# A change to a kernel

A Trainium2 kernel in raw Bass. Each change is traced through the code before it is run; then its result is given, and at the end why.

## The inputs

From the reference program:

~~~python
kernel_name = 'mk_adj_ffn_d2_adj_r2_2b304d'
~~~

The reference program's inputs, by name, type and shape:

~~~text
x: float32 [8192, 128]
adj: int32 [8192, 8192]
L0_gnn_W: float32 [128, 128]
L0_gnn_a: float32 [256, 1]
L0_ffn_W_gat: float32 [128, 16]
L0_ffn_att_src: float32 [4, 4]
L0_ffn_att_dst: float32 [4, 4]
L0_ffn_b_gat: float32 [16]
L0_ffn_ln_gamma: float32 [16]
L0_ffn_ln_beta: float32 [16]
L0_ffn_W1: float32 [4, 128, 256]
L0_ffn_b1: float32 [4, 256]
L0_ffn_W2: float32 [4, 256, 128]
L0_ffn_b2: float32 [4, 128]
L0_ffn_edge_index: int32 [2, 524288]
L1_gnn_W1: float32 [128, 128]
L1_gnn_b1: float32 [128]
L1_gnn_W2: float32 [128, 128]
L1_gnn_Ww: float32 [1, 128]
L1_gnn_bw: float32 [1]
L1_ffn_router_w: float32 [8, 128]
L1_ffn_w1: float32 [8, 341, 128]
L1_ffn_w2: float32 [8, 128, 341]
L1_ffn_w3: float32 [8, 341, 128]
~~~

## The kernel

This version passes the check below. Parts that the changes do not touch are left out, as marked.

~~~python
import math
from contextlib import ExitStack
import concourse.bass as bass
from concourse import mybir
ALU = mybir.AluOpType
ACT = mybir.ActivationFunctionType
AX = mybir.AxisListType
F32 = mybir.dt.float32
BF16 = mybir.dt.bfloat16
I32 = mybir.dt.int32
U16 = mybir.dt.uint16
U8 = mybir.dt.uint8
FP8 = mybir.dt.float8e4
P = 128
# ... lines 15 to 23 left out
class Chain:
    def __init__(self, eng, sem):
        self.eng, self.sem, self.n = eng, sem, 0
    def __call__(self, ins):
        self.n += 1
        ins.then_inc(self.sem, 1)
        self.eng.wait_ge(self.sem, self.n)
class Phase:
# ... lines 32 to 41 left out
    def sbuf(self, name, shape, dtype=F32):
        return self.stack.enter_context(self.nc.sbuf_tensor(f"{self.tag}_{name}", shape, dtype))
    def psum(self, name, shape, dtype=F32):
        return self.stack.enter_context(self.nc.psum_tensor(f"{self.tag}_{name}", shape, dtype))
    def sem(self, name):
        sem = self.nc.alloc_semaphore(f"{self.tag}_{name}")
        self.taken.append(sem.num)
        return sem
    def sems(self, *names):
        return [self.sem(n) for n in names]
def norm_whole(nc, dve, step, X, Y, work, small, rsqrt_ready, sqrt_done, width):
    T = X.shape[1]
    mean, var, rstd = small[:, 0, :], small[:, 1, :], small[:, 2, :]
    step(nc.vector.tensor_reduce(mean, X[:], AX.X, ALU.add))
    step(nc.vector.tensor_scalar(mean, mean, 1.0 / width, None, ALU.mult))
    step(nc.vector.tensor_tensor(Y[:], X[:], mean.unsqueeze(2).to_broadcast([P, T, width]), ALU.subtract))
    step(nc.vector.tensor_tensor(work, Y[:], Y[:], ALU.mult))
    step(nc.vector.tensor_reduce(var, work, AX.X, ALU.add))
    step(nc.vector.tensor_scalar(var, var, 1.0 / width, EPS, ALU.mult, ALU.add))
    nc.vector.tensor_copy(rstd, var).then_inc(rsqrt_ready, 1)
    dve.wait_ge(sqrt_done, 1)
    step(nc.vector.reciprocal(rstd, var))
    step(nc.vector.tensor_tensor(Y[:], Y[:], rstd.unsqueeze(2).to_broadcast([P, T, width]), ALU.mult))
def make_identity(nc, ident):
    with Phase(nc, "id") as ph:
        zeroed, made = ph.sems("zeroed", "made")
        with nc.Block() as block:
            @block.gpsimd
            def _(pool):
                nc.gpsimd.memset(ident[:], 0.0).then_inc(zeroed, 1)
                pool.wait_ge(zeroed, 1)
# ... lines 73 to 79 stand in the diff
    Q = 4
    QT = T // Q
    HE = W_gat.shape[1]
    NH, NE = att_src.shape
    with Phase(nc, "pj1") as ph:
        Y = ph.sbuf("Y", [P, T, D])
        E = ph.sbuf("E", [P, T, D])
        Wg = ph.sbuf("Wg", [P, HE])
        att = ph.sbuf("att", [P, 2, HE])
        rows = ph.sbuf("rows", [P, T, HE + 2 * NH])
        prod = ph.sbuf("prod", [P, T, HE])
        small = ph.sbuf("small", [P, 4, T])
        st6 = ph.sbuf("st6", [P, T, 6])
# ... lines 93 to 98 stand in the diff
            return slice(q * QT, (q + 1) * QT)
        with nc.Block() as block:
            @block.sync
            def _(sp):
                xv = x.rearrange("(t p) d -> p t d", p=P)
                for q in range(Q):
                    sp.dma_start(Y[:, quarter(q), :], xv[:, quarter(q), :]).then_inc(x_in[q], 16)
                sp.dma_start(Wg[:], W_gat).then_inc(w_in, 16)
                for k, v in enumerate((att_src, att_dst)):
                    sp.dma_start(att[:, k, :], v.rearrange("(o h) e -> o (h e)", o=1).to_broadcast([P, HE])).then_inc(w_in, 16)
                sp.wait_ge(tab_ok, 1)
                sp.dma_start(tab.rearrange("(t p) c -> p t c", p=P), rows[:]).then_inc(tab_out, 16)
                sp.wait_ge(tab_out, 16)
            @block.vector
            def _(dve):
                step = Chain(dve, dve_step)
                def statistics(q):
                    qs = quarter(q)
                    dve.wait_ge(exp_ok, q + 1)
                    step(nc.vector.tensor_scalar(E[:, qs, :], E[:, qs, :], 1.0, -1.0, ALU.min, ALU.add))
                    step(nc.vector.scalar_tensor_tensor(out=X[:, qs, :], in0=X[:, qs, :], scalar=0.0, in1=E[:, qs, :], op0=ALU.max, op1=ALU.add))
                    dve.wait_ge(x_in[q], 16)
                    step(nc.vector.tensor_tensor(X[:, qs, :], X[:, qs, :], Y[:, qs, :], ALU.add))
                    for t in range(q * QT, (q + 1) * QT):
                        ins = nc.vector.bn_stats(st6[:, t, :], X[:, t, :])
                    step(ins)
                    step(nc.vector.tensor_tensor(shift[:, qs], st6[:, qs, 1], st6[:, qs, 4], ALU.subtract))
                    step(nc.vector.tensor_tensor(shift[:, qs], shift[:, qs], shift[:, qs], ALU.mult))
                    step(nc.vector.tensor_tensor(var[:, qs], st6[:, qs, 2], st6[:, qs, 5], ALU.add))
                    step(nc.vector.scalar_tensor_tensor(out=var[:, qs], in0=shift[:, qs], scalar=D / 4.0, in1=var[:, qs], op0=ALU.mult, op1=ALU.add))
                    step(nc.vector.tensor_scalar(var[:, qs], var[:, qs], 1.0 / D, EPS, ALU.mult, ALU.add))
                    dve.sem_inc(var_ok, 1)
                    step(nc.vector.tensor_tensor(mean[:, qs], st6[:, qs, 1], st6[:, qs, 4], ALU.add))
                def scales(q):
                    qs = quarter(q)
                    dve.wait_ge(sqrt_ok, q + 1)
# ... lines 135 to 140 stand in the diff
                dve.wait_ge(h_ok, 1)
                hrow = PS[:, 4:6, :].rearrange("p b c -> p (b c)")
                nc.vector.tensor_copy(rows[:, :, 0:HE], hrow.rearrange("p (t c) -> p t c", t=T))
                dve.wait_ge(w_in, 48)
                for k in range(2):
                    step(nc.vector.tensor_tensor(prod[:], hrow.rearrange("p (t c) -> p t c", t=T),
                                                 att[:, k, :].unsqueeze(1).to_broadcast([P, T, HE]), ALU.mult))
                    step(nc.vector.tensor_reduce(rows[:, :, HE + k * NH:HE + (k + 1) * NH],
                                                 prod[:].rearrange("p t (h e) -> p t h e", h=NH), AX.X, ALU.add))
                dve.sem_inc(tab_ok, 1)
# ... lines 151 to 156 stand in the diff
                    nc.scalar.activation(rstd[:, quarter(q)], var[:, quarter(q)], ACT.Sqrt).then_inc(sqrt_ok, 1)
                    act.wait_ge(rstd_ok, q + 1)
                    for t in range(q * QT, (q + 1) * QT):
                        ins = nc.scalar.activation(Y[:, t, :], X[:, t, :], ACT.Identity, bias=shift[:, t:t + 1], scale=rstd[:, t:t + 1])
                        if t % 4 == 3:
                            ins.then_inc(y_ok, 1)
                    for g in range(q * QT // 4, (q + 1) * QT // 4):
                        act.wait_ge(xt_ok, g + 1)
                        nc.scalar.copy(XT[:, 4 * g:4 * g + 4, :], PS[:, g % 4, :].rearrange("p (t d) -> p t d", t=4)).then_inc(xt_out, 1)
            @block.tensor
            def _(pe):
                pe.wait_ge(w_in, 48)
                def project(g):
                    pe.wait_ge(xt_out, g + 1)
                    for t in range(4 * g, 4 * g + 4):
                        o = t * HE
                        ins = nc.tensor.matmul(PS[:, 4 + o // BANK, o % BANK:o % BANK + HE], XT[:, t, :], Wg[:], start=True, stop=True)
                    return ins
                for g in range(G):
                    pe.wait_ge(y_ok, g + 1)
                    if g >= 4:
                        pe.wait_ge(xt_out, g - 3)
                    for k in range(4):
                        ins = nc.tensor.transpose(PS[:, g % 4, k * P:(k + 1) * P], Y[:, 4 * g + k, :], ident[:])
                    ins.then_inc(xt_ok, 1)
# ... lines 182 to 192 left out
def sort_and_project(nc, ident, edge_index, N, rec, plan, self_idx, self_rec, ctl, endi, cont, repeat, runs,
                     x, W, a, H, stored_rows, WD, srow, scol, dcol, low, levels):
# ... lines 195 to 198 left out
    LMAX = rec.shape[0] // P
# ... lines 200 to 204 left out
    T, D = H.shape[1], H.shape[2]
    G = T // 4
    assert T * D == 2 * CE and CE >= 4 * 4 * D
    with Phase(nc, "sort") as ph:
# ... lines 209 to 214 left out
        before = ph.sbuf("before", [P, P])
# ... lines 216 to 221 left out
        with Phase(nc, "pack") as pk:
            scratch = H[:].rearrange("p t d -> p (t d)").bitcast(I32)
# ... lines 224 to 241 left out
            HX = offB[:].bitcast(F32)[:, 0:16 * D].rearrange("p (b t d) -> p b t d", b=4, t=4)
            HG, XT = [HX[:, k] for k in range(2)], [HX[:, 2 + k] for k in range(2)]
# ... lines 244 to 264 left out
            x_in = [pk.sem(f"x_in{k}") for k in range(4)]
            h_out = [pk.sem(f"h_out{k}") for k in range(2)]
# ... lines 267 to 271 left out
            with nc.Block() as block:
                @block.sync
                def _(sp):
# ... lines 275 to 285 left out
                    rv = rec.rearrange("(p a t) c -> a p (t c)", p=P, a=4)
# ... lines 287 to 321 left out
                def _(dve):
# ... lines 323 to 334 left out
                    step(nc.vector.tensor_tensor(WD[:, 0:D], Wt, Wlast, ALU.subtract))
                    step(nc.vector.tensor_copy(WD[:, D:D + 1], ident[:, D - 1:D]))
# ... lines 337 to 388 left out
                    for k in range(CE.bit_length() - 1):
# ... lines 390 to 396 left out
                        if k == 5:
                            dve.wait_ge(d_ok, G)
                            both_scores = SC[:, 0:2 * T].rearrange("p (t k) -> p t k", k=2)
                            step(nc.vector.tensor_copy(scol[:], both_scores[:, :, 0]))
                            dve.sem_inc(scol_ok, 1)
                            step(nc.vector.tensor_copy(dcol[:], both_scores[:, :, 1]))
                            step(nc.vector.tensor_reduce(ext[:, 0:1], dcol[:], AX.X, ALU.max))
                            step(nc.vector.tensor_reduce(ext[:, 1:2], dcol[:], AX.X, ALU.min))
# ... lines 405 to 411 left out
                        elif k == 7:
                            dve.wait_ge(all_ok, 1)
                            step(nc.vector.tensor_copy(ext[:], MS[:, P:P + 2]))
                            step(nc.vector.tensor_scalar(low[:], ext[:, 0:1], -REACH, None, ALU.add))
# ... lines 416 to 418 left out
                            step(nc.vector.tensor_copy(levels[:], lev[:]))
# ... lines 420 to 443 left out
                    step(nc.vector.tensor_copy(ctl[0:1, 1:2], scri[0:1, 1:2]))
                    step(nc.vector.tensor_scalar(ctl[0:1, 2:3], scri[0:1, 1:2], -1.0, float(LMAX // CHUNK), ALU.mult, ALU.add))
# ... lines 446 to 448 left out
                    step(nc.vector.tensor_scalar(ctl[0:1, 0:1], scri[0:1, 2:3], (2 * GC).bit_length() - 1, None, ALU.arith_shift_right))
# ... lines 450 to 452 left out
                    step(nc.vector.tensor_scalar(ctl[0:1, 3:4], scri[0:1, 3:4], GC.bit_length() - 1, None, ALU.arith_shift_right))
                @block.scalar
                def _(act):
# ... lines 456 to 474 left out
                    for g in range(G + 1):
# ... lines 476 to 484 left out
                        if g:
# ... lines 486 to 488 left out
                            nc.scalar.copy(XT[(g - 1) % 2], TP[:, (g - 1) % 2, :].rearrange("p (t d) -> p t d", t=4)).then_inc(t_out, 1)
# ... lines 490 to 492 left out
                    act.dma_start(srow[0:N, :].rearrange("(t p) o -> t (p o)", p=P), srows).then_inc(s_out, 16)
                    act.dma_start(srow[N:, :].rearrange("(t p) o -> t (p o)", p=P), srows[0:4, :]).then_inc(s_out, 16)
# ... lines 495 to 502 left out
                def _(pe):
# ... lines 504 to 508 left out
                    def scores(g):
                        pe.wait_ge(t_out, g + 1)
                        for t in range(4):
                            u = 4 * g + t
                            ins = nc.tensor.matmul(SC[:, 2 * u:2 * u + 2], XT[g % 2][:, t, :], wa[:], start=True, stop=True)
# ... lines 514 to 525 left out
                    nc.tensor.transpose(ST[0:T, 0:P], scol[:], ident[:]).then_inc(s_turned, 1)
# ... lines 527 to 535 left out
        with Phase(nc, "count") as pc:
# ... lines 537 to 553 left out
            with nc.Block() as block:
# ... lines 555 to 565 left out
                def _(dve):
                    groups = dve.value_load(ctl[0:1, 0:1], min_val=1, max_val=CE // (2 * GC))
                    same_groups = dve.value_load(ctl[0:1, 3:4], min_val=1, max_val=HC // GC)
# ... lines 569 to 598 left out
                def _(pe):
                    groups = pe.value_load(ctl[0:1, 0:1], min_val=1, max_val=CE // (2 * GC))
                    same_groups = pe.value_load(ctl[0:1, 3:4], min_val=1, max_val=HC // GC)
# ... lines 602 to 620 left out
        with Phase(nc, "place") as pp:
# ... lines 622 to 625 left out
            dcol = [pp.sbuf(f"dcol{k}", [P, GC]) for k in range(2)]
# ... lines 627 to 646 left out
            with nc.Block() as block:
                @block.gpsimd
                def _(pool):
                    for f in range(2, NF):
                        pool.indirect_dma_start(rec, bass.IndirectOffsetOnAxis(ap=self_idx[:, f:f + 1], axis=0),
# ... lines 652 to 654 left out
                def _(sp):
                    sp.dma_start(H[:], stored_rows).then_inc(rows_in, 16)
                    for h in range(2):
                        cols = slice(h * HC, (h + 1) * HC + 2 * GC * h)
                        sp.wait_ge(plan_ok, h + 1)
                        sp.dma_start(plan[:, cols, :], recs[:, cols, :]).then_inc(plan_out, 16)
# ... lines 661 to 663 left out
                def _(dve):
                    groups = dve.value_load(ctl[0:1, 0:1], min_val=1, max_val=CE // (2 * GC))
# ... lines 666 to 680 left out
                    def offsets(g, b):
                        cols = bass.ds(g * GC, GC)
                        nc.vector.tensor_copy(dcol[b][:], dstF[:, cols]).then_inc(col_ok, 1)
                        nc.vector.tensor_tensor(OF[b][:], value[:, 0:NF, :], offB[:, cols].unsqueeze(1).to_broadcast([P, NF, GC]),
                                                ALU.is_equal).then_inc(off_ok, 1)
                    def picks(at, b, looks, hits_done, picks_done):
# ... lines 687 to 692 left out
                        nc.vector.tensor_tensor(pos[:, bass.ds(at, GC)], sel[:, b, :], rank[:, b, :], ALU.add).then_inc(placed, 1)
                    parts(0, 0)
                    offsets(0, 0)
                    with dve.Fori(0, groups) as i:
                        for b in range(2):
# ... lines 698 to 704 left out
                            for c in range(GC):
                                nc.vector.scalar_tensor_tensor(
                                    out=hit[:, c, :], in0=DD[b][:, c * P:(c + 1) * P], scalar=dcol[b][:, c:c + 1], in1=before[:],
# ... lines 708 to 712 left out
                    end(nc.vector.memset(H[:, :, D - 1], 1.0))
# ... lines 714 to 721 left out
                def _(act):
                    groups = act.value_load(ctl[0:1, 0:1], min_val=1, max_val=CE // (2 * GC))
# ... lines 724 to 739 left out
                def _(pe):
                    groups = pe.value_load(ctl[0:1, 0:1], min_val=1, max_val=CE // (2 * GC))
# ... lines 742 to 781 left out
def scatter_records(nc, pool, ph, rec, plan, self_idx, self_rec, ctl):
    HC = 8
    GROUP = 2 * HC
    LAST = rec.shape[0] - 1
    SELF = 16
    ahead = ph.sbuf("ahead", [P, GROUP, 3], I32)
    part = [ph.sbuf(f"part{h}", [P, HC, 3], I32) for h in range(2)]
    ahead_in, copied, passed = ph.sem("ahead_in"), ph.sem("part_copied"), ph.sem("scat_passed")
    scat = [ph.sem(f"scat{h}") for h in range(2)]
    groups = pool.value_load(ctl[0:1, 0:1], min_val=1, max_val=(plan.shape[1] - GROUP) // GROUP)
    pool.dma_start(ahead[:], plan[:, 0:GROUP, :]).then_inc(ahead_in, 16)
    for f in range(2):
        pool.indirect_dma_start(rec, bass.IndirectOffsetOnAxis(ap=self_idx[:, f:f + 1], axis=0),
                                self_rec[:, f, :], None).then_inc(scat[f], 16)
    with pool.Fori(0, groups) as i:
        pool.wait_ge(ahead_in, i * 16 + 16)
        pool.sem_inc(passed, 1)
        for h in range(2):
            pool.wait_ge(scat[h], i * (16 * HC) + SELF)
            pool.sem_inc(passed, 1)
            nc.gpsimd.tensor_copy(part[h][:], ahead[:, h * HC:(h + 1) * HC, :]).then_inc(copied, 1)
            pool.wait_ge(copied, 2 * i + h + 1)
            pool.sem_inc(passed, 1)
            if h:
                pool.dma_start(ahead[:], plan[:, bass.ds((i + 1) * GROUP, GROUP), :]).then_inc(ahead_in, 16)
            for c in range(HC):
                pool.indirect_dma_start(rec, bass.IndirectOffsetOnAxis(ap=part[h][:, c, 2:3], axis=0),
                                        part[h][:, c, 0:2], None, bounds_check=LAST, oob_is_err=False).then_inc(scat[h], 16)
    scattered = pool.snap(groups * (16 * HC) + SELF)
    loaded = pool.snap(groups * 16 + 16)
    for h in range(2):
        pool.wait_ge(scat[h], scattered)
        pool.sem_inc(passed, 1)
    pool.wait_ge(ahead_in, loaded)
    pool.sem_inc(passed, 1)
# ... lines 817 to 821 left out
    T = score.shape[1]
# ... lines 823 to 834 left out
def gate_nodes(nc, ident, rec, tab, runs, ctl, endi, cont, repeat, b_gat, ln_gamma, ln_beta, gates, XT, W1, b1, W2, b2, y, YB, y_in):
    N, TW = tab.shape
    NE = gates.shape[1]
    HE = b_gat.shape[0]
# ... lines 839 to 842 left out
    LMAX = rec.shape[0] // P
# ... lines 844 to 846 left out
    rv = rec.rearrange("(p t) c -> p t c", p=P)
    nv = runs.rearrange("(p t) c -> p t c", p=P)
    D, HID = W1.shape[1], W1.shape[2]
# ... lines 850 to 856 left out
    with Phase(nc, "gat") as ph:
# ... lines 858 to 860 left out
        after = ph.sbuf("after", [P, 2], I32)
        with Phase(nc, "runs") as pr:
# ... lines 863 to 880 left out
            passed = pr.sem("passed")
            rc_in = [pr.sem(f"rc_in{k}") for k in range(2)]
            gt_in = [pr.sem(f"gt_in{k}") for k in range(2)]
            rn_out = [pr.sem(f"rn_out{k}") for k in range(2)]
# ... lines 885 to 899 left out
            y_out = [pr.sem(f"y_out{e}") for e in range(NE)]
            def flat(x):
                return x.rearrange("p h c -> p (h c)")
            with nc.Block() as block:
                @block.sync
                def _(sp):
                    pairs = sp.value_load(ctl[0:1, 1:2], min_val=pairs_min, max_val=LMAX // (2 * CK) - 1)
# ... lines 907 to 928 left out
                def _(pool):
                    pairs = pool.value_load(ctl[0:1, 1:2], min_val=pairs_min, max_val=LMAX // (2 * CK) - 1)
                    pool.wait_ge(firsti_ok, 1)
                    for b in range(2):
                        pool.indirect_dma_start(firstg[:, b, :], None, tab, bass.IndirectOffsetOnAxis(ap=firsti[:], axis=0)).then_inc(gt_in[b], 16)
                    with pool.Fori(0, pairs) as i:
                        for b in range(2):
# ... lines 936 to 939 left out
                            for c in range(CK):
                                pool.indirect_dma_start(GT[b][:, c, :], None, tab,
                                                        bass.IndirectOffsetOnAxis(ap=RC[b][:, c, 1:2], axis=0)).then_inc(gt_in[b], 16)
                @block.vector
                def _(dve):
                    pairs = dve.value_load(ctl[0:1, 1:2], min_val=pairs_min, max_val=LMAX // (2 * CK) - 1)
# ... lines 946 to 1016 left out
                def _(act):
                    pairs = act.value_load(ctl[0:1, 1:2], min_val=pairs_min, max_val=LMAX // (2 * CK) - 1)
# ... lines 1019 to 1067 left out
                def _(pe):
                    def hidden(g, e):
                        for k in range(K):
# ... lines 1071 to 1073 left out
                            nc.tensor.matmul(HP[:, e % 2 * K + k, :], up[:, e, k * P:(k + 1) * P], XT[:, bass.ds(g * GQ, GQ), :],
# ... lines 1075 to 1100 left out
        with Phase(nc, "carry") as pc:
# ... lines 1102 to 1134 left out
            Q = 4
            QF = NF // Q
            same_in, par_in, carried, node_ok, node_exp, var_ok, sqrt_ok, top_ok, top_exp, gates_ok, gates_out = pc.sems(
                "same_in", "par_in", "carried", "node_ok", "node_exp", "var_ok", "sqrt_ok", "top_ok", "top_exp", "gates_ok", "gates_out")
            run_in = [pc.sem(f"run_in{q}") for q in range(Q)]
            dve_step, ends_ok, turned_ok, ex_ok, exp_ok, handed_ok, back_ok, spread_ok, placed, counted = pc.sems(
                "dve_step", "ends_ok", "turned_ok", "ex_ok", "exp_ok", "handed_ok", "back_ok", "spread_ok", "placed", "counted")
            with nc.Block() as block:
                @block.vector
                def _(dve):
# ... lines 1145 to 1219 left out
                    for q in range(Q):
# ... lines 1221 to 1236 left out
                def _(act):
# ... lines 1238 to 1241 left out
                    for q in range(Q):
# ... lines 1243 to 1263 left out
                @block.sync
                def _(sp):
                    sp.dma_start(lastrow[:], tab[N - 1:N, :].to_broadcast([P, TW])).then_inc(same_in, 16)
                    sp.dma_start(owna[:], tab.rearrange("(p f) c -> p f c", p=P)[:, :, HE + NH:TW]).then_inc(same_in, 16)
                    for k, v in enumerate((b_gat, ln_gamma, ln_beta)):
                        sp.dma_start(par[:, k, :], v.rearrange("(o c) -> o c", o=1).to_broadcast([P, HE])).then_inc(par_in, 16)
                    for j in range(len(YB)):
                        sp.dma_start(YB[j][:], y[1 + j * NE:1 + (j + 1) * NE].rearrange("e p c -> p e c")).then_inc(y_in[j], 16)
                    sp.wait_ge(gates_ok, 1)
                    sp.dma_start(gates.rearrange("(p f) e -> p f e", p=P), sc[:]).then_inc(gates_out, 16)
                    sp.wait_ge(gates_out, 16)
                @block.gpsimd
                def _(pool):
                    nc.gpsimd.iota(count[:], pattern=[[1, P]], base=0, channel_multiplier=0,
                                   allow_small_or_imprecise_dtypes=True).then_inc(counted, 1)
                    for f in range(NF):
                        pool.indirect_dma_start(RE[:, f, :], None, runs, bass.IndirectOffsetOnAxis(ap=endi[:, f:f + 1], axis=0)).then_inc(run_in[f // QF], 16)
                    for q in range(Q):
                        pool.wait_ge(run_in[q], 16 * QF)
MOST_LEVELS = 1 << 18
class LoopSteps:
    def __init__(self, eng, sem, base=0):
        self.eng, self.sem, self.base, self.n = eng, sem, base, 0
    def __call__(self, ins):
        self.n += 1
        ins.then_inc(self.sem, 1)
# ... lines 1290 to 1296 stand in the diff
    D1 = D + 1
    RT = 4
    R = RT * P
    NB = N // R
    JB = CW // P
    C = T // JB
    LAG = 4
    LIFT = 1
    PROJECT = 4
    NBUF = 4
    NAT = 4
    V = T // 2
    VC = JB // 2
    ON_ACT = (3, 5, 7)
    assert C % NBUF == 0 and C % NAT == 0 and V % 8 == 0 and LAG <= VC
    def copies(v):
        act = (v + 1) // 8 * len(ON_ACT) + sum(k <= v % 8 for k in ON_ACT) if (v + 1) % 8 else (v + 1) // 8 * len(ON_ACT)
        return act, v + 1 - act
    def copier(v):
        return 0 if v % 8 in ON_ACT else 1
    PER_BLOCK = copies(V - 1)
    with Phase(nc, "at0") as ph:
        AD = [ph.sbuf(f"adj{b}", [P, RT, CW], I32) for b in range(NBUF)]
        AT = [ph.sbuf(f"turned{b}", [P, JB, R], U8) for b in range(NAT)]
        RL = [ph.sbuf(f"rl{b}", [P, 2, R]) for b in range(NBUF)]
        PT = [ph.sbuf(f"pt{b}", [P, 2, R]) for b in range(NBUF)]
        flat = ph.sbuf("flat", [P, T])
        fe = ph.sbuf("fe", [P, 2, T])
        steep = ph.sbuf("steep", [P, T])
        ev = ph.sbuf("ev", [P, T])
        qs = ph.sbuf("qs", [P, R])
        qraw = ph.sbuf("qraw", [P, R])
# ... lines 1329 to 1339 stand in the diff
        OUT = ph.psum("out", [P, R])
        RES = ph.psum("resp", [P, 2, 2, 256])
        start_ok, sum_ok, sum_out, mean_ok, mean_out, dve_step, passed = ph.sems(
            "start_ok", "sum_ok", "sum_out", "mean_ok", "mean_out", "dve_step", "passed")
        turned, relud, made, mult, agg_out, projected, res_out, ev_ok, exp_ok, q_ok, q_out = ph.sems(
            "turned", "relud", "made", "mult", "agg_out", "projected", "res_out", "ev_ok", "exp_ok", "q_ok", "q_out")
        h_ok, low_ok, s_in = ph.sems("h_ok", "low_ok", "s_in")
        copied = [ph.sem("copied_act"), ph.sem("copied_dve")]
        in_b = [ph.sem(f"in{b}") for b in range(NBUF)]
        stored = [ph.sem(f"stored{b}") for b in range(NAT)]
        adj_t = adj.rearrange("(q t p) (c w) -> q c t p w", p=P, t=RT, w=CW)
        bits = [AD[b][:].rearrange("p t w -> p (t w)").bitcast(FP8).rearrange("p (t w k) -> p t w k", t=RT, k=4) for b in range(NBUF)]
        START, AT_LEVEL, IN_BODY = 2, 8, 9
        def nested(eng, level_start, body, level_end):
            n = eng.value_load(levels[0:1, 0:1], min_val=1, max_val=MOST_LEVELS)
            with eng.Fori(0, n) as l:
                if level_start is not None:
                    level_start(l)
                with eng.Fori(0, NB) as i:
                    body(l, i, l * NB + i, l * (NB + 1) + i)
                if level_end is not None:
                    level_end(l)
            return n
        with nc.Block() as block:
            @block.gpsimd
            def _(pool):
                beside(pool, ph)
            @block.sync
            def _(sp):
                def row(i):
                    return srow[bass.ds(i * R, R), :].rearrange("(o c) k -> o (c k)", o=1).to_broadcast([P, R])
                def load(i, q, c):
                    sp.wait_ge(turned, q * V + (c + 1) * VC)
                    sp.sem_inc(passed, 1)
                    for t in range(RT):
                        sp.dma_start(AD[c % NBUF][:, t, :], adj_t[i, c, t]).then_inc(in_b[c % NBUF], 16)
                def body(l, i, following):
# ... lines 1377 to 1385 left out
                n = sp.value_load(levels[0:1, 0:1], min_val=1, max_val=MOST_LEVELS)
                with sp.Fori(0, n) as l:
# ... lines 1388 to 1390 left out
                    with sp.Fori(0, NB - 1) as i:
                        body(l, i, i + 1)
                    body(l, NB - 1, 0)
            @block.scalar
            def _(act):
                def level_start(l):
# ... lines 1397 to 1414 left out
                def store(i, q, c):
                    for x in range(2):
                        act.wait_ge(copied[x], q * PER_BLOCK[x] + copies((c + 1) * VC - 1)[x] + 1)
                    act.dma_start(adjT[i, :, c * JB:(c + 1) * JB, :], AT[c % NAT][:]).then_inc(stored[c % NAT], 16)
# ... lines 1419 to 1422 left out
                def body(l, i, q, e):
# ... lines 1424 to 1438 left out
                n = nested(act, level_start, body, lambda l: lift(l * NB + NB, l * (NB + 1) + NB))
# ... lines 1440 to 1444 left out
            def _(dve):
                def level_start(l):
                    step = LoopSteps(dve, dve_step, START + l * (AT_LEVEL + (NB + 1) * IN_BODY))
                    step.now(nc.vector.tensor_scalar(ev[:], dcol[:], low[:, 0:1], REACH, ALU.subtract, ALU.min))
# ... lines 1449 to 1452 left out
                    step.now(nc.vector.tensor_scalar(enough[:, RT:], scol[:], low[:, 0:1], STEEP, ALU.add, ALU.is_ge))
                    step(nc.vector.tensor_scalar(enough[:, RT:], enough[:, RT:], 0.5 * math.exp(0.99 * STEEP), 5e-7, ALU.mult, ALU.max))
                    dve.wait_ge(exp_ok, l + 1)
                    step.now(nc.vector.tensor_tensor(H[:], H[:], flat[:].unsqueeze(2).to_broadcast([P, T, D]), ALU.mult))
                    dve.sem_inc(h_ok, 1)
                    dve.wait_ge(s_in, l * (16 * (NB + 1)) + 16)
                    step.now(nc.vector.tensor_scalar(qraw[:], qs[:], low[:, 0:1], STEEP, ALU.add, ALU.min))
                    dve.sem_inc(q_ok, 1)
                    dve.sem_inc(passed, 1)
                def finish(step, e, rows):
# ... lines 1463 to 1467 left out
                    step.now(nc.vector.tensor_tensor(st[:, 0, :], st[:, 0, :], todo[:, rows], ALU.mult))
                    step(nc.vector.tensor_tensor(todo[:, rows], todo[:, rows], st[:, 0, :], ALU.subtract))
                    step.now(nc.vector.reciprocal(st[:, 2, :], st[:, 1, :]))
                    step.now(nc.vector.tensor_tensor(st[:, 2, :], st[:, 2, :], st[:, 0, :], ALU.mult))
                    step.now(nc.vector.tensor_tensor(res[:, :, 0:D], res[:, :, 0:D], st[:, 2, :].unsqueeze(2).to_broadcast([P, RT, D]), ALU.mult))
                    step.now(nc.vector.tensor_tensor(prop[:, rows, :], prop[:, rows, :], res[:, :, 0:D], ALU.add))
# ... lines 1474 to 1486 left out
                def body(l, i, q, e):
                    step = LoopSteps(dve, dve_step, START + AT_LEVEL + l * (AT_LEVEL + (NB + 1) * IN_BODY) + i * IN_BODY)
                    for v in range(V):
# ... lines 1490 to 1495 left out
                        if v == PROJECT + 3:
                            finish(step, e, bass.ds(i * RT, RT))
                        if v == V // 2:
                            dve.wait_ge(q_out, e + 1)
                            dve.wait_ge(s_in, e * 16 + 32)
                            nc.vector.tensor_scalar(qraw[:], qs[:], low[:, 0:1], STEEP, ALU.add, ALU.min).then_inc(q_ok, 1)
                    assert step.n == IN_BODY, step.n
                def level_end(l):
                    step = LoopSteps(dve, dve_step, START + AT_LEVEL + l * (AT_LEVEL + (NB + 1) * IN_BODY) + NB * IN_BODY)
                    finish(step, l * (NB + 1) + NB, slice(T, T + RT))
                    nc.vector.tensor_scalar(low[:], low[:], -REACH, None, ALU.add).then_inc(low_ok, 1)
                    dve.wait_ge(low_ok, l + 1)
                nc.vector.memset(one[:], 1.0)
                nc.vector.memset(less[:], -1.0)
                nc.vector.memset(OUT[:], 0.0)
                dve.sem_inc(q_ok, 1)
                nc.vector.memset(enough[:, 0:RT], 0.0)
                nc.vector.tensor_scalar(identS[:], ident[:], 1.0 / BYTE_ONE, None, ALU.mult).then_inc(start_ok, 1)
                dve.sem_inc(made, NBUF)
                dve.sem_inc(res_out, 1)
                nc.vector.memset(fe[:], 0.0)
                step = LoopSteps(dve, dve_step)
                step(nc.vector.memset(todo[:], 1.0))
                step.now(nc.vector.memset(prop[:], 0.0))
                dve.wait_ge(sum_ok, 1)
                nc.vector.tensor_scalar(agg[:, 0:P], OUT[:, 0:P], 1.0 / N, None, ALU.mult).then_inc(sum_out, 1)
                dve.wait_ge(mean_ok, 1)
# ... lines 1523 to 1531 stand in the diff
                    c = v // VC
                    if v % VC == 0:
                        pe.wait_ge(in_b[c % NBUF], q * (64 * C // NBUF) + 64 * (c // NBUF) + 64)
                    x = copier((v - 2) % V)
                    pe.wait_ge(copied[x], q * PER_BLOCK[x] + (copies(v - 2)[x] if v >= 2 else copies(V + v - 2)[x] - PER_BLOCK[x]) + 1)
                def turn(v):
                    c = v // VC
                    for k in range(2):
                        for t in range(RT):
                            o = (2 * v + k) % JB * P
                            ins = nc.tensor.matmul(TP[v % 2][:, k, t * P:(t + 1) * P], bits[c % NBUF][:, t, o:o + P, 0], identS[:], start=True, stop=True)
                    ins.then_inc(turned, 1)
                def multiply(q, e, v):
                    if v == 0:
                        pe.wait_ge(agg_out, e + 1)
                    pe.wait_ge(made, q * V + v + 1 + NBUF)
                    for k in range(2):
                        u = 2 * v + k
                        ins = nc.tensor.matmul(OUT[:], H[:, u, :], PT[v % NBUF][:, k, :], start=(u == 0), stop=(u == T - 1))
                    ins.then_inc(mult, 1)
                def project(e):
                    pe.wait_ge(agg_out, e + 1)
                    pe.wait_ge(res_out, e + 1)
                    for t in range(RT):
                        ins = nc.tensor.matmul(RES[:, t // 2, t % 2, 0:D1], agg[:, t * P:(t + 1) * P], WD[:], start=True, stop=True)
                    ins.then_inc(projected, 1)
                def body(l, i, q, e):
# ... lines 1559 to 1568 left out
                for k in range(T):
                    ins = nc.tensor.matmul(OUT[:, 0:P], H[:, k, :], one[:], start=(k == 0), stop=(k == T - 1))
                ins.then_inc(sum_ok, 1)
                pe.wait_ge(sum_out, 1)
                nc.tensor.matmul(RES[:, 0, 0, 0:D], agg[:, 0:P], WD[:, 0:D], start=True, stop=True).then_inc(mean_ok, 1)
# ... lines 1574 to 1582 left out
                nested(pe, lambda l: (pe.wait_ge(h_ok, l + 1), pe.sem_inc(passed, 1)), body, lambda l: project(l * (NB + 1) + NB))
def attend_route(nc, ident, adjT, X, F, row_w, dcol, low, levels, router_w, slots, tiles):
    T, D = F.shape[1], F.shape[2]
    N = T * P
    D1 = D + 1
    QT = adjT.shape[3] // P
# ... lines 1589 to 1599 left out
    with Phase(nc, "at1") as ph:
# ... lines 1601 to 1604 left out
        todo = ph.sbuf("todo", [P, T])
# ... lines 1606 to 1646 left out
        table_step = ph.sem("table_step")
        dest_ok, sent, all_sent, rw_in, r_ok, r_out, made, pool_step, count_ok, zeroed = ph.sems(
            "dest_ok", "sent", "all_sent", "rw_in", "r_ok", "r_out", "made", "pool_step", "count_ok", "zeroed")
        in_b = [ph.sem(f"in{b}") for b in range(NBUF)]
        scat = [ph.sem(f"scat{g}") for g in range(GB)]
# ... lines 1652 to 1655 left out
        def nested(eng, level_start, body):
            n = eng.value_load(levels[0:1, 0:1], min_val=1, max_val=MOST_LEVELS)
            with eng.Fori(0, n) as l:
                if level_start is not None:
                    level_start(l)
                with eng.Fori(0, NQ // GB) as i:
                    body(l, i, l * (NQ // GB) + i)
        with nc.Block() as block:
            @block.sync
            def _(sp):
                def body(l, i, q):
                    for g in range(GB):
                        for c in range(C):
# ... lines 1669 to 1671 left out
                            sp.dma_start(MB[c % NBUF][:], adjT[i * GB + g, :, c * JB:(c + 1) * JB, :]).then_inc(in_b[c % NBUF], 16)
# ... lines 1673 to 1675 left out
                nested(sp, None, body)
# ... lines 1677 to 1683 left out
            def _(pool):
# ... lines 1685 to 1700 left out
                def body(l, i, q):
# ... lines 1702 to 1712 left out
                nested(pool, None, body)
                pool.sem_inc(all_sent, 1)
            @block.tensor
            def _(pe):
# ... lines 1717 to 1764 left out
                n = pe.value_load(levels[0:1, 0:1], min_val=1, max_val=MOST_LEVELS)
# ... lines 1766 to 1776 left out
            def _(act):
                def level_start(l):
# ... lines 1779 to 1783 left out
                def body(l, i, q):
# ... lines 1785 to 1795 left out
                nested(act, level_start, body)
            @block.vector
            def _(dve):
                def level_start(l):
                    step = LoopSteps(dve, dve_step, START + l * (AT_LEVEL + NQ // GB * IN_BODY))
                    step.now(nc.vector.tensor_scalar(ev[:], dcol[:], low[:, 0:1], LEVEL, ALU.subtract, ALU.min))
                    step.now(nc.vector.tensor_scalar(low[:], low[:], -LEVEL, None, ALU.add))
# ... lines 1803 to 1834 left out
                def finish(step, i, q, g, x):
# ... lines 1836 to 1842 left out
                    step(nc.vector.scalar_tensor_tensor(out=st[:, 0:1], in0=total, scalar=0.5, in1=todo[:, t], op0=ALU.is_gt, op1=ALU.mult))
# ... lines 1844 to 1846 left out
                    nc.vector.tensor_tensor(todo[:, t], todo[:, t], st[:, 0:1], ALU.subtract)
# ... lines 1848 to 1855 left out
                def route(step, i, q, g):
                    b = q * GB + g
                    mean, var, rstd, odd = (small[:, k, :] for k in range(4))
# ... lines 1859 to 1871 left out
                    step.now(nc.vector.tensor_tensor(mean, st6[:, :, 1], st6[:, :, 4], ALU.add))
                    step.now(nc.vector.tensor_scalar(mean, mean, 0.5, None, ALU.mult))
# ... lines 1874 to 1877 left out
                    for x in range(QT):
                        ins = nc.vector.tensor_scalar(Y[g][0][:, x, 0:D], line(x), mean[:, x:x + 1], rstd[:, x:x + 1], ALU.subtract, ALU.mult)
# ... lines 1880 to 1918 left out
                def body(l, i, q):
# ... lines 1920 to 1948 left out
                step(nc.vector.memset(todo[:], -0.5))
                step.now(nc.vector.tensor_scalar(neg_w[:], row_w[:], -1.0, None, ALU.mult))
                dve.wait_ge(made, 1)
                nested(dve, level_start, body)
# ... lines 1953 to 1955 left out
def experts(nc, tag, X, XT, G, hidden, up, down, gate=None, b1=None, b2=None, gates=None, out=None):
    T, D = X.shape[1], X.shape[2]
# ... lines 1958 to 1964 left out
    with Phase(nc, tag) as ph:
# ... lines 1966 to 1974 left out
        gates_in = ph.sem("gates_in")
        n_in = 0 if gate is not None else NE * K + 1
        with nc.Block() as block:
# ... lines 1978 to 1991 left out
            def _(pe):
                def hidden_part(g, e, k):
# ... lines 1994 to 1997 left out
                    for s, w in enumerate([up] if gate is None else [up, gate]):
                        ins = nc.tensor.matmul(HP[0:n, u % 2, s, :], w[:, e, o:o + n], XT[:, bass.ds(g * GT, GT), :], start=True, stop=True)
# ... lines 2000 to 2070 left out
def experts_routed(nc, ident, X, F, hidden, weights, slots, tiles, y, out):
    T, D = X.shape[1], X.shape[2]
    N = T * P
# ... lines 2074 to 2076 left out
    QT = 16
# ... lines 2078 to 2084 left out
    with Phase(nc, "ex1") as ph:
# ... lines 2086 to 2099 left out
        sl_in = [ph.sem(f"sl_in{b}") for b in range(B)]
        wb_in = [ph.sem(f"wb_in{b}") for b in range(B)]
        y_out = [ph.sem(f"y_out{b}") for b in range(B)]
        z_in = [ph.sem(f"z_in{q}") for q in range(NQ)]
# ... lines 2104 to 2253 left out
def combine_project(nc, ident, X, F, gates, y, YB, y_in, w1, w2, w3, wts, row_w, dcol, low, levels, W1, b1, W2, Ww, bw):
    T, D = X.shape[1], X.shape[2]
# ... lines 2256 to 2263 left out
    Q = 4
    QG, QT, QE = NG // Q, T // Q, NE1 // Q
    NT = 3
    assert NG == 2 * NY and NE1 == 8 and GQ == 4
    with Phase(nc, "cmb") as ph:
# ... lines 2269 to 2280 left out
        scol = ph.sbuf("scol", [P, T])
# ... lines 2282 to 2291 left out
        raw_in = [ph.sem(f"raw_in{b}") for b in range(2)]
        w_out = [ph.sem(f"w_out{b}") for b in range(2)]
# ... lines 2294 to 2296 left out
        mean, var, rstd, shift = (small[:, k, :] for k in range(4))
        def quarter(q):
            return slice(q * QT, (q + 1) * QT)
        with nc.Block() as block:
# ... lines 2301 to 2374 left out
            def _(act):
# ... lines 2376 to 2388 left out
                for q in range(Q):
# ... lines 2390 to 2408 left out
            def _(dve):
# ... lines 2410 to 2420 left out
                def statistics(q):
# ... lines 2422 to 2432 left out
                    step(nc.vector.tensor_tensor(mean[:, qs], st6[:, qs, 1], st6[:, qs, 4], ALU.add))
                def scales(q):
# ... lines 2435 to 2437 left out
                    step(nc.vector.scalar_tensor_tensor(out=shift[:, qs], in0=mean[:, qs], scalar=-0.5, in1=rstd[:, qs], op0=ALU.mult, op1=ALU.mult))
# ... lines 2439 to 2450 left out
                for q in range(Q):
# ... lines 2452 to 2458 left out
                scales(Q - 1)
                add_rows(Q - 1)
                dve.wait_ge(d_ok, NG)
                both = SC[:, 0:2 * T].rearrange("p (t k) -> p t k", k=2)
                step(nc.vector.tensor_scalar(scol[:], both[:, :, 0], bias[:, 2:3], None, ALU.add))
                step(nc.vector.tensor_copy(dcol[:], both[:, :, 1]))
                step(nc.vector.tensor_reduce(ext[:, 0:1], dcol[:], AX.X, ALU.max))
                step(nc.vector.tensor_reduce(ext[:, 1:2], dcol[:], AX.X, ALU.min))
                step(nc.vector.tensor_scalar(ext[:, 1:2], ext[:, 1:2], -1.0, None, ALU.mult))
                step(nc.vector.tensor_reduce(ext[:, 2:3], scol[:], AX.X, ALU.max))
# ... lines 2469 to 2475 left out
                step(nc.vector.tensor_scalar(low[:], ext[:, 0:1], -LEVEL, None, ALU.add))
# ... lines 2477 to 2479 left out
                step(nc.vector.tensor_copy(levels[:], lev[:]))
                step(nc.vector.tensor_scalar(row_w[:], scol[:], ext[:, 2:3], -LEVEL, ALU.subtract, ALU.max))
                dve.sem_inc(u_ok, 1)
def graph_network(nc, x, adj, L0_gnn_W, L0_gnn_a, L0_ffn_W_gat, L0_ffn_att_src, L0_ffn_att_dst, L0_ffn_b_gat,
# ... lines 2484 to 2486 left out
    N, D = x.shape
    T = N // P
    NE0, NE1 = L0_ffn_W1.shape[0], L1_ffn_w1.shape[0]
    HID1 = L1_ffn_w1.shape[1]
    NH, HE = L0_ffn_att_src.shape[0], L0_ffn_b_gat.shape[0]
    CHUNK = 32
    LMAX = (-(-(L0_ffn_edge_index.shape[1] + N) // (P * CHUNK)) + 1) * CHUNK
    def dram(name, shape, dtype=F32):
        return nc.dram_tensor(name, shape, dtype).ap()
    adjT = dram("adjT", (T // 4, P, T, 4 * P), U8)
    rec = dram("rec", (P * LMAX, 2), I32)
    plan = dram("plan", (P, L0_ffn_edge_index.shape[1] // P + 16, 3), I32)
    tab = dram("tab", (N, HE + 2 * NH))
    runs = dram("runs", (P * LMAX, 2 * NH + HE))
    gates0 = dram("gates0", (N, NE0))
    rows0 = dram("rows0", (P, T, D))
    y0 = dram("y0", (1 + T // 4 * NE0, P, BANK))
    srow = dram("srow", (N + 4 * P, 1))
    SLOT_TILES = 2 * N // BANK + NE1 - 1
    slots = dram("slots", (NE1 * (N + BANK) + BANK, D + 2))
    y1 = dram("y1", (2 * N, D))
    wts = dram("wts", (NE1, P, 2 * HID1 + len(hidden_parts(HID1)) * D))
    with Phase(nc, "top") as top:
        ident = top.sbuf("ident", [P, P])
        ctl = top.sbuf("ctl", [1, 4], I32)
        repeat = top.sbuf("repeat", [P, T])
        endi = top.sbuf("endi", [P, T], I32)
        cont = top.sbuf("cont", [P, T])
        make_identity(nc, ident)
        self_idx = top.sbuf("self_idx", [P, T], I32)
        self_rec = top.sbuf("self_rec", [P, T, 2], I32)
        H = top.sbuf("H", [P, T, D])
        WD = top.sbuf("WD", [P, D + 1])
        scol = top.sbuf("scol", [P, T])
        dcol = top.sbuf("dcol", [P, T])
        low = top.sbuf("low", [P, 1])
        levels = top.sbuf("levels", [1, 1], I32)
        sort_and_project(nc, ident, L0_ffn_edge_index, N, rec, plan, self_idx, self_rec, ctl, endi, cont, repeat, runs,
# ... lines 2525 to 2532 stand in the diff
        low1 = top.sbuf("low1", [P, 1])
# ... lines 2534 to 2540 stand in the diff
                       L0_ffn_ln_beta, gates0, XT, L0_ffn_W1, L0_ffn_b1, L0_ffn_W2, L0_ffn_b2, y0, YB, y_in)
            combine_project(nc, ident, X, F, gates0, y0, YB, y_in, L1_ffn_w1, L1_ffn_w2, L1_ffn_w3, wts, row_w, dcol1, low1, levels1,
                            L1_gnn_W1, L1_gnn_b1, L1_gnn_W2, L1_gnn_Ww, L1_gnn_bw)
        tiles = top.sbuf("tiles", [1, 2, SLOT_TILES + 3], I32)
        attend_route(nc, ident, adjT, X, F, row_w, dcol1, low1, levels1, L1_ffn_router_w, slots, tiles)
        experts_routed(nc, ident, X, F, HID1, wts, slots, tiles, y1, out)
def kernel(**inputs):
    import numpy as np
    import concourse.bacc as _bacc
    from concourse import mybir as _mybir
    from concourse.bass_utils import run_bass_kernel_spmd as _run
    nc = _bacc.Bacc("TRN2", target_bir_lowering=False, num_devices=1)
    arrays, args = {}, {}
    for name, value in inputs.items():
        a = np.ascontiguousarray(np.asarray(value))
        arrays[f"in_{name}_dram"] = a
        args[name] = nc.dram_tensor(f"in_{name}_dram", a.shape, _mybir.dt.from_np(a.dtype), kind="ExternalInput").ap()
    out = nc.dram_tensor("out_0_dram", inputs["x"].shape, F32, kind="ExternalOutput").ap()
    graph_network(nc, out=out, **args)
    r = _run(nc, [arrays], core_ids=[0])
    return np.asarray(r.results[0]["out_0_dram"])
~~~

## The check

Each version is built for the chip and then run in the instruction-level simulator with its race detector on. The run must end, and the outputs must be finite and agree with the reference within bounds. A version can fail by a data race, a semaphore race, a deadlock, NaN or inf, wrong values, a read of memory that it has not written, or a refusal by the build. The simulator fills memory that was never written with NaN and refuses most reads of bytes that still belong to an earlier tile.

## Change 1, to the kernel above

~~~diff
--- before.py
+++ after.py
@@ -73,7 +73,7 @@
                 nc.gpsimd.affine_select(out=ident[:], in_=ident[:], compare_op=ALU.not_equal, fill=1.0, base=0,
                                         pattern=[[-1, P]], channel_multiplier=1).then_inc(made, 1)
                 pool.wait_ge(made, 1)
-def project_edges(nc, ident, x, X, W_gat, att_src, att_dst, XT, tab):
+def project_edges(nc, ident, x, X, W_gat, att_src, att_dst, XT, tab, mean_row, todo):
     N, D = x.shape
     T = N // P
     G = T // 4
@@ -93,6 +93,7 @@
         PS = ph.psum("ps", [P, 6, BANK])
         w_in, exp_ok, var_ok, sqrt_ok, rstd_ok, dve_step, y_ok = ph.sems("w_in", "exp_ok", "var_ok", "sqrt_ok", "rstd_ok", "dve_step", "y_ok")
         xt_ok, xt_out, h_ok, tab_ok, tab_out = ph.sems("xt_ok", "xt_out", "h_ok", "tab_ok", "tab_out")
+        mixed = ph.sem("mixed")
         x_in = [ph.sem(f"x_in{q}") for q in range(Q)]
         mean, var, rstd, shift = (small[:, k, :] for k in range(4))
         def quarter(q):
@@ -135,6 +136,12 @@
                     step(nc.vector.reciprocal(rstd[:, qs], rstd[:, qs]))
                     step(nc.vector.scalar_tensor_tensor(out=shift[:, qs], in0=mean[:, qs], scalar=-0.5, in1=rstd[:, qs], op0=ALU.mult, op1=ALU.mult))
                     dve.sem_inc(rstd_ok, 1)
+                def lonely(q):
+                    for t in range(q * QT, (q + 1) * QT):
+                        ins = nc.vector.scalar_tensor_tensor(out=X[:, t, :], in0=mean_row[:], scalar=todo[:, t + 4:t + 5], in1=X[:, t, :], op0=ALU.mult, op1=ALU.add)
+                    ins.then_inc(mixed, 1)
+                for q in range(Q):
+                    lonely(q)
                 for q in range(Q):
                     statistics(q)
                     scales(q)
@@ -151,6 +158,7 @@
             @block.scalar
             def _(act):
                 for q in range(Q):
+                    act.wait_ge(mixed, q + 1)
                     nc.scalar.activation(E[:, quarter(q), :], X[:, quarter(q), :], ACT.Exp).then_inc(exp_ok, 1)
                 for q in range(Q):
                     act.wait_ge(var_ok, q + 1)
@@ -1290,7 +1298,7 @@
         return self.base + self.n
     def now(self, ins):
         self.eng.wait_ge(self.sem, self(ins))
-def attend_leaky(nc, adj, adjT, H, WD, srow, scol, dcol, low, levels, prop, ident, beside):
+def attend_leaky(nc, adj, adjT, H, WD, srow, scol, dcol, low, levels, prop, ident, mean, todo, beside):
     D = prop.shape[2]
     T = prop.shape[1] - 4
     N = T * P
@@ -1329,11 +1337,9 @@
         qrow = ph.sbuf("qrow", [P, R])
         less = ph.sbuf("less", [P, 1])
         enough = ph.sbuf("enough", [P, T + RT])
-        todo = ph.sbuf("todo", [P, T + RT])
         agg = ph.sbuf("agg", [P, R])
         res = ph.sbuf("res", [P, RT, D1])
         st = ph.sbuf("st", [P, 3, RT])
-        mean = ph.sbuf("mean", [P, D])
         one = ph.sbuf("one", [P, P])
         identS = ph.sbuf("identS", [P, P], BF16)
         TP = [ph.psum(f"tp{b}", [P, 2, R]) for b in range(2)]
@@ -1523,9 +1529,7 @@
                 nc.vector.tensor_copy(mean[:], RES[:, 0, 0, 0:D]).then_inc(mean_out, 1)
                 copy(0, 0)
                 copy(0, 1)
-                n = nested(dve, level_start, body, level_end)
-                for t in range(T):
-                    ins = nc.vector.scalar_tensor_tensor(out=prop[:, t + RT, :], in0=mean[:], scalar=todo[:, t + RT:t + RT + 1], in1=prop[:, t + RT, :], op0=ALU.mult, op1=ALU.add)
+                nested(dve, level_start, body, level_end)
             @block.tensor
             def _(pe):
                 def room(q, v):
@@ -2525,8 +2529,10 @@
                          x, L0_gnn_W, L0_gnn_a, H, rows0, WD, srow, scol, dcol, low, levels)
         wide = top.sbuf("X", [P, T + 4, D])
         X = wide[:, 4:, :]
+        mean_row = top.sbuf("mean_row", [P, D])
+        todo = top.sbuf("todo", [P, T + 4])
         attend_leaky(nc, adj, adjT, H, WD, srow, scol, dcol, low, levels, wide, ident,
-                     beside=lambda pool, at: scatter_records(nc, pool, at, rec, plan, self_idx, self_rec, ctl))
+                     mean=mean_row, todo=todo, beside=lambda pool, at: scatter_records(nc, pool, at, rec, plan, self_idx, self_rec, ctl))
         F = H
         row_w = top.sbuf("row_w", [P, T])
         dcol1 = top.sbuf("dcol1", [P, T])
@@ -2534,7 +2540,7 @@
         levels1 = top.sbuf("levels1", [1, 1], I32)
         with Phase(nc, "f0") as ph:
             XT = F
-            project_edges(nc, ident, x, X, L0_ffn_W_gat, L0_ffn_att_src, L0_ffn_att_dst, XT, tab)
+            project_edges(nc, ident, x, X, L0_ffn_W_gat, L0_ffn_att_src, L0_ffn_att_dst, XT, tab, mean_row, todo)
             YB = [ph.sbuf(f"YB{j}", [P, NE0, BANK]) for j in range(8)]
             y_in = [ph.sem(f"y_in{j}") for j in range(8)]
             gate_nodes(nc, ident, rec, tab, runs, ctl, endi, cont, repeat, L0_ffn_b_gat, L0_ffn_ln_gamma,
~~~

### Trace

1. The diff, hunk by hunk.
- The `project_edges` signature gains `mean_row, todo`.
- A new semaphore `mixed` is allocated in phase `pj1`.
- The vector program gains `lonely(q)`, run for all four quarters ahead of `statistics`. It reads `mean_row`, `todo[:, t+4]` and `X[:, t, :]`, and writes `X[:, t, :]`.
- The scalar program gains `act.wait_ge(mixed, q + 1)` before each Exp.
- `attend_leaky` takes `mean, todo` as arguments, and its two `at0` buffers of those names go away.
- The T-instruction tail after `nested(dve, ...)` goes away, and so does the name `n`.
- `graph_network` allocates `mean_row` [P, D] and `todo` [P, T+4] in `top` and passes them to both calls.

2. Argument binding. The `attend_leaky` signature ends `prop, ident, mean, todo, beside`. The call passes `wide, ident` positionally and then `mean=mean_row, todo=todo, beside=...`. Every parameter is bound once. The `project_edges` call ends `XT, tab, mean_row, todo`, matching its signature. Inside `project_edges` the line `mean, var, rstd, shift = (small[:, k, :] ...)` binds a local `mean`. Does it shadow the new operand? No: `lonely` reads `mean_row[:]`, a different name. Tensor names are `top_mean_row` and `top_todo`; `attend_route` makes its own `todo` under tag `at1`. No clash.

3. Sizes. `assert NG == 2 * NY`, taken with eight `YB` buffers and four tiles to a group, suggests T = 64. The hrow view agrees: two banks of 512 floats hold T * HE = 1024, so HE = 16. With D = 128, `mean_row` is 512 bytes and `todo` is 68 * 4 = 272 bytes per partition. In `at0` the same two shapes left the phase, so its sum is unchanged except for possible padding. In the later phases (`pj1`, `runs`, `carry`, `cmb`, `at1`, `ex1`) the top allocation is 784 bytes larger. The buffers of most of those phases are left out, so that total cannot be formed. The growth is small.

4. Same arithmetic on the same elements? The old tail wrote `prop[:, t + RT, :]` from `mean`, `todo[:, t + RT]` and the same row of `prop`, with RT = 4. The new code has `X = wide[:, 4:, :]`, so `X[:, t, :]` is `wide[:, t + 4, :]`, and the scalar is `todo[:, t + 4:t + 5]`. For t = 0 that is row 4 with column 4; for t = 31, row 35 with column 35; for t = 63, row 67 with column 67, the last of 68. QT = 16, so `lonely(0)` covers t = 0..15, `lonely(1)` 16..31, `lonely(3)` 48..63. Each tile is covered exactly once and nothing is out of bounds.

5. Who writes the operands first? `step(nc.vector.memset(todo[:], 1.0))` covers all 68 columns. `finish` updates `todo[:, rows]` once per row group, and the last group is `slice(T, T + RT)`, which is 64..67, in `level_end`. `nc.vector.tensor_copy(mean[:], RES[:, 0, 0, 0:D])` fills all 128 columns of `mean_row`. All of these sit in the `at0` vector program, so no NaN-filled byte is read.

6. Is the final `todo` write complete before `lonely` reads it in another block? In `finish` the subtract is passed to `step` as a counted increment of `dve_step`. It is followed by `step.now(nc.vector.reciprocal(st[:, 2, :], ...))`, which waits for a count that includes it. The last `step.now` waits for the `prop` add. Both buffers are therefore settled on the vector engine before `level_end` reaches its `low_ok` wait. The copy into `mean` increments `mean_out`; whether a wait meets it is in the left-out lines. The in-order vector instructions and counted waits that follow place its completion long before. `lonely` is on the same engine, so this does not rest on a cross-engine order.

7. Does something between the two calls need the finished X? Between them `graph_network` sets `F = H` and allocates `row_w`, `dcol1`, `low1` and similar. No instruction reads X. The `beside` scatter receives `rec, plan, self_idx, self_rec, ctl`, none of which is X, `todo` or `mean_row`.

8. Readers of X in `pj1`. The sync engine loads `Y[:, quarter(q), :]` and never touches X. The scalar engine's first reader is Exp of `X[:, quarter(q), :]`, now behind `act.wait_ge(mixed, q + 1)`. Only `ins.then_inc(mixed, 1)` raises `mixed`, once per quarter on the sixteenth instruction. For q = 0 the wait needs 1, which t = 15 gives; for q = 3 it needs 4, which t = 63 gives. Does the increment also cover t = 0..14? The Trainium skill's PSUM page states that the VectorE queue is strict FIFO and that engine-attached updates fire on completion. Its VectorE page says the next op does not start until the pipe empties, but warns that this does not make a same-engine read-after-write safe without a semaphore. Here the reader is another engine, behind the last instruction's completion. The fifteen earlier ones are ahead of t = 15 in that strict FIFO queue, so its increment covers them too. Closed.

9. Vector hazards inside `lonely`. Each instruction reads and writes its own tile t only. Input and output are the same elements in the same order, and with two SBUF tensor inputs no 2-port mode applies. Neighbouring instructions have disjoint outputs, and `mean_row` and `todo` are only read. All three operands start at partition 0, so the quadrant hang clause has no start-quadrant mismatch. The scalar is a [P, 1] fp32 operand, which is legal.

10. Does `statistics(q)` read X before `lonely(q)` has landed? Its first line is `dve.wait_ge(exp_ok, q + 1)`. `exp_ok` reaches q + 1 only when Exp q completes, and that Exp waited for `mixed >= q + 1`. The vector engine's wait therefore carries completion of its own `lonely(q)` through the scalar engine. The write back into X by `op0=ALU.max` also comes after that Exp has read X. `lonely(3)` writes quarter 3 only, while Exp 0 may be reading quarter 0: disjoint.

11. Deadlock? All 64 `lonely` instructions wait for nothing in this phase. `mixed` therefore climbs to 4, the four Exps run, `exp_ok` climbs to 4, and `statistics(0..3)` proceed with `x_in` as before. The scalar loop on `var_ok` starts after the four Exps, as before. No cycle. `mixed` has one incrementing engine and one waiting engine, so no other increment can meet its wait.

12. `dve_step` in `pj1`. `Chain` counts only what goes through `step`, and `lonely` does not. `self.n` still matches the semaphore. In `at0` the removed tail had neither increment nor wait, and its loop did not use `n`, so no other engine's count changes. `nested` still returns a value that is merely dropped.

13. Lifetimes. `mean_row` and `todo` live in `top`, so `pj1` buffers cannot overlay them. Left inside `at0` they would have been freed before the later read; the move keeps them allocated through it. PSUM is untouched.

14. Weighing. The riskiest new access is Exp reading X right after `lonely` on another engine. It is closed by `act.wait_ge(mixed, q + 1)` and, on the way back, by `dve.wait_ge(exp_ok, q + 1)`. What stays open is 784 more bytes per partition in later phases whose totals are not printed. The forecast is a pass.

Verdict before the run: it passes the check (chance of passing: 89 in 100).

### Result

The version passed the check. It also gave the right result on a Trainium2 chip.

## Why change 1 passed

A near version deadlocked:

~~~text
DeadlockException: Deadlock detected!
simulate(): machine quiescent with 51 timeline(s) still parked — deadlock:
  core 0 I-4400: parked on SemWait { wait: SyncWait { sync_type: semaphore, id: 110, ant_name: Some("pj1_tab_ok"), wait_mode: sem_ge_imm, wait_value: Some(1), wait_reg: None }, receive_overhead_ns: 0 }
  core 0 I-4475: parked on SemWait { wait: SyncWait { sync_type: semaphore, id: 103, ant_name: Some("pj1_sqrt_ok"), wait_mode: sem_ge_imm, wait_value: Some(1), wait_reg: None }, receive_overhead_ns: 7 }
[cut]
~~~

From that version to this one:

~~~diff
--- before.py
+++ after.py
@@ -141,8 +141,7 @@
                         ins = nc.vector.scalar_tensor_tensor(out=X[:, t, :], in0=mean_row[:], scalar=todo[:, t + 4:t + 5], in1=X[:, t, :], op0=ALU.mult, op1=ALU.add)
                     ins.then_inc(mixed, 1)
-                lonely(0)
                 for q in range(Q):
-                    if q + 1 < Q:
-                        lonely(q + 1)
+                    lonely(q)
+                for q in range(Q):
                     statistics(q)
                     scales(q)
~~~

The likeliest place to break was a cycle between the vector and scalar programs through `mixed` and `sqrt_ok`. The scalar program issues all four Exps, each behind `act.wait_ge(mixed, q + 1)`, before its first Sqrt. On the vector side `scales(q)` waits for `sqrt_ok` at q + 1. All four increments of `mixed` must therefore be issued before the first `scales`. The separate loop `for q in range(Q): lonely(q)` does that, and `lonely` waits for nothing.

The near version ran `lonely(0)`, `lonely(1)`, `statistics(0)`, `scales(0)`. `mixed` stood at 2, so Exp 0 and Exp 1 ran and Exp 2 waited for 3. `lonely(2)` came only after `scales(0)`, which waited for a Sqrt queued behind Exp 2 and Exp 3. The message shows that end: I-4475 is parked on `pj1_sqrt_ok` for value 1. I-4400, on `pj1_tab_ok` for 1, is the sync engine's wait behind the vector program. The scalar side's wait on `mixed` is likely in the cut part.

The deciding rule is in the code: each engine meets its waits in program order. The data order holds too, since Exp q waits for `lonely(q)`'s last instruction, and `statistics(q)` waits for Exp q through `exp_ok`.

The trace in hindsight. Step 11 decided it: all the `lonely` instructions come first and wait for nothing, so `mixed` reaches 4, the four Exps run, and the Sqrts follow. That is the condition the near version broke. Steps 8 and 10 closed the data order. Step 3 rested on a guess for T = 64 and on left-out buffers for the later phases; the pass settles that the extra 784 bytes fit. Step 6 left open whether a wait meets `mean_out`, with those lines not shown; the simulator pass shows no race reported there, and the chip run gave the right result.

To carry over. When work that signals another engine is moved into a staged loop, write out both engines' programs in order and check that every increment needed before the other engine's first reply is issued before the wait for that reply.
